# A change to a kernel

A Trainium2 kernel in raw Bass for eight cores. Each change is traced through the code before it is run; then its result is given, and at the end why.

## The inputs

From the reference program:

~~~python
kernel_name = 'mk_sandwich_d1_jaxref_1024_4a10fc'
def setup_inputs(seed: int = 0):
    np.random.seed(seed)
    _w = jnp.asarray
    def _L0_attn_setup():
        import jax, jax.numpy as jnp
        import numpy as np
        B, S, HID = (4, 1024, 1024)
        H, D = (16, 64)
        NEG_INF = -10000000000.0
        def rope_alternate(inputs, position, min_timescale=1.0, max_timescale=10000.0):
            d = inputs.shape[-1]
            half = d // 2
            fraction = 2.0 * jnp.arange(half, dtype=jnp.float32) / d
            timescale = min_timescale * (max_timescale / min_timescale) ** fraction
            sinusoid = position[:, :, None, None] / timescale
            sin, cos = (jnp.sin(sinusoid), jnp.cos(sinusoid))
            first, second = jnp.split(inputs, 2, axis=-1)
            return jnp.concatenate([(first * cos - second * sin).astype(inputs.dtype), (second * cos + first * sin).astype(inputs.dtype)], axis=-1)
        key = jax.random.key(seed)
        k1, k2, k3 = jax.random.split(key, 3)
        x = jax.random.normal(k1, (B, S, HID), dtype=jnp.float32)
        wqkv = jax.random.normal(k2, (HID, 3 * H * D), dtype=jnp.float32) * (1.0 / np.sqrt(HID))
        wo = jax.random.normal(k3, (H * D, HID), dtype=jnp.float32) * (1.0 / np.sqrt(H * D))
        return {'x': x, 'wqkv': wqkv, 'wo': wo}
    _L0_attn_in = _L0_attn_setup()
    def _L0_ffn_setup():
        import jax, jax.numpy as jnp
        import numpy as np
        HIDDEN = 1024
        INNER = 4096
        def _weight_quant(w):
            scale = 1.0 / jnp.clip(jnp.mean(jnp.abs(w)), 1e-05)
            wq = jnp.clip(jnp.round(w * scale), -1.0, 1.0) / scale
            return w + jax.lax.stop_gradient(wq - w)
        def _act_quant(x):
            scale = 127.0 / jnp.clip(jnp.max(jnp.abs(x), axis=-1, keepdims=True), 1e-05)
            xq = jnp.clip(jnp.round(x * scale), -128.0, 127.0) / scale
            return x + jax.lax.stop_gradient(xq - x)
        def _bitlinear(x, w):
            return jnp.einsum('bsi,oi->bso', _act_quant(x), _weight_quant(w))
        key = jax.random.key(seed)
        k0, k1, k2, k3 = jax.random.split(key, 4)
        x = jax.random.normal(k0, (4, 2048, HIDDEN), dtype=jnp.float32)
        w_gate = jax.random.normal(k1, (INNER, HIDDEN), dtype=jnp.float32) / np.sqrt(HIDDEN)
        w_up = jax.random.normal(k2, (INNER, HIDDEN), dtype=jnp.float32) / np.sqrt(HIDDEN)
        w_down = jax.random.normal(k3, (HIDDEN, INNER), dtype=jnp.float32) / np.sqrt(INNER)
        return {'x': x, 'w_gate': w_gate, 'w_up': w_up, 'w_down': w_down}
    _L0_ffn_in = _L0_ffn_setup()
    _d = {
        "L0_attn_x": _L0_attn_in["x"],
        "L0_attn_wqkv": _L0_attn_in["wqkv"],
        "L0_attn_wo": _L0_attn_in["wo"],
        "L0_ffn_w_gate": _L0_ffn_in["w_gate"],
        "L0_ffn_w_up": _L0_ffn_in["w_up"],
        "L0_ffn_w_down": _L0_ffn_in["w_down"],
    }
    _x0 = _d["L0_attn_x"]
    _d["L0_attn_x"] = jax.random.normal(jax.random.fold_in(jax.random.key(seed), 1), (4, 4096, 1024), dtype=_x0.dtype)
    del _x0
    return _d
~~~

## The kernel

This version passes the check below. Parts that the changes do not touch are left out, as marked.

~~~python
import numpy as np
import ml_dtypes
from contextlib import ExitStack
import concourse.bass as bass
import concourse.mybir as mybir
from concourse.bass_utils import run_bass_kernel_spmd
F32 = mybir.dt.float32
BF16 = mybir.dt.bfloat16
FP8 = mybir.dt.float8e4
AF = mybir.ActivationFunctionType
ALU = mybir.AluOpType
AX = mybir.AxisListType.X
B, S, DM, H, DH, INNER = 4, 4096, 1024, 16, 64, 4096
NT = 2048
NKB = S // 128
EPS = 1e-5
MAGIC = 12582912.0
PI = 3.14159274
C1 = 6.28125
C2 = 0.0019353071795864769
# ... lines 21 to 26 stand in the diff
    M_ORDER += chunks[:3] + ([(s_ - 1, None)] if s_ else []) + chunks[3:]
M_ORDER += [(3, None)]
NM = len(M_ORDER)
NG = 40
def rows_at(h, s_):
    return NM * h + M_ORDER.index((s_, None)) + 1
def group(n):
# ... lines 34 to 49 stand in the diff
    x_h = nc.dram_tensor("xp", [S, DM], F32, kind="ExternalInput")
    wk_h = nc.dram_tensor("wk", [DM, DM], F32, kind="ExternalInput")
    wq_h = nc.dram_tensor("wq", [DM, DM], F32, kind="ExternalInput")
    wv_h = nc.dram_tensor("wv", [DM, DM], F32, kind="ExternalInput")
    wo_h = nc.dram_tensor("wo", [DM, DM], F32, kind="ExternalInput")
    wg_h = nc.dram_tensor("wgt", [DM, INNER], F32, kind="ExternalInput")
    wu_h = nc.dram_tensor("wut", [DM, INNER], F32, kind="ExternalInput")
    wd_h = nc.dram_tensor("wdt", [INNER, DM], F32, kind="ExternalInput")
    mask_h = nc.dram_tensor("masks", [128, 512], BF16, kind="ExternalInput")
    pos_h = nc.dram_tensor("pos", [128, 1024], F32, kind="ExternalInput")
    frac_h = nc.dram_tensor("frac", [128, 1], F32, kind="ExternalInput")
    idn_h = nc.dram_tensor("ident", [128, 128], BF16, kind="ExternalInput")
    zero_h = nc.dram_tensor("zeros", [2, NT], BF16, kind="ExternalInput")
    out_h = nc.dram_tensor("out", [NT, DM], F32, kind="ExternalOutput")
# ... lines 64 to 74 stand in the diff
    acc = esP.enter_context(nc.psum_tensor("acc", [128, 512], F32))
    mp = [esP.enter_context(nc.psum_tensor("mp%d" % i, [128, 512], F32))
          for i in range(3)]
    esP.close()
    esP = ExitStack()
    esP.enter_context(nc.psum_tensor("sp_acc", [128, 2560], F32))
    mt = [esP.enter_context(nc.psum_tensor("mt%d" % i, [128, 1024], BF16))
          for i in range(3)]
    esP.close()
    lp = es.enter_context(nc.psum_tensor("lp", [128, 2048], F32))
    cp = es.enter_context(nc.psum_tensor("cp", [128, 1024], F32))
    dp = es.enter_context(nc.psum_tensor("dp", [128, 1024], F32))
    def sbuf(stack, name, shape, dt):
# ... lines 88 to 96 stand in the diff
    cc = sbuf(es, "cc", [128, 2], F32)
    esW = ExitStack()
    wt = sbuf(esW, "wt", [128, 2 * 2048], F32)
    esW.close()
    woS = sbuf(es, "woS", [128, 8 * 1024], BF16)
    esA = ExitStack()
    wkS = sbuf(esA, "wkS", [128, 8 * 1024], BF16)
    wqS = sbuf(esA, "wqS", [128, 8 * 1024], BF16)
    wvS = sbuf(esA, "wvS", [128, 8 * 1024], BF16)
    xin = sbuf(esA, "xin", [128, 4 * 1024], F32)
    xn = sbuf(esA, "xn", [128, 4 * 1024], BF16)
    xnT = sbuf(esA, "xnT", [128, 2 * 4096], BF16)
# ... lines 109 to 126 left out
    wgS = sbuf(es, "wgS", [128, 8 * 4096], FP8)
    wuS = sbuf(es, "wuS", [128, 8 * 4096], FP8)
    wdS = sbuf(es, "wdS", [128, 32 * 1024], FP8)
    w8S = [wgS, wuS, wdS]
# ... lines 131 to 141 stand in the diff
    nm = sbuf(esB, "nm", [128, 4], F32)
    tri = sbuf(esB, "tri", [128, 4 * 66], BF16)
    esB.close()
# ... lines 145 to 169 left out
    esC.close()
    def sem(name):
# ... lines 172 to 183 stand in the diff
    d_wt = [sem("d_wt0"), sem("d_wt1")]
    d_wu = [sem("d_wu0"), sem("d_wu1")]
# ... lines 186 to 191 stand in the diff
    d_wo = sem("d_wo")
    d_ct = [sem("d_ct0"), sem("d_ct1")]
# ... lines 194 to 197 left out
    g_cst = sem("g_cst")
# ... lines 199 to 202 left out
    g_kb = sem("g_kb")
    g_w8 = sem("g_w8")
    g_cn = sem("g_cn")
    g_r1 = sem("g_r1")
    g_r2 = sem("g_r2")
    g_r3 = sem("g_r3")
# ... lines 209 to 214 stand in the diff
    s_silu = sem("s_silu")
    s_qt = sem("s_qt")
    v_mv = sem("v_mv")
    v_xn = sem("v_xn")
    v_kr = sem("v_kr")
    v_qr = sem("v_qr")
    v_rot = sem("v_rot")
    v_wsum = sem("v_wsum")
    v_wsc = sem("v_wsc")
    v_m = sem("v_m")
    v_hl = sem("v_hl")
    v_rl = sem("v_rl")
# ... lines 227 to 236 left out
    v_dr = sem("v_dr")
    v_out = sem("v_out")
# ... lines 239 to 245 stand in the diff
    t_o = sem("t_o")
    t_g = sem("t_g")
    t_u = sem("t_u")
    t_dn = sem("t_dn")
    def weight_src(n):
        wi, r = divmod(n, 16)
        if wi < 2:
            src = w_in[wi].ap()[(r // 2) * 128:(r // 2 + 1) * 128,
                                (r % 2) * 2048:(r % 2 + 1) * 2048]
        else:
            src = w_in[2].ap()[r * 256:(r + 1) * 256, :].rearrange(
                "(a p) f -> p a f", p=128)
        return src, wi, r * 2048
    def wt_half(n):
        if n < 32:
            return wt[:, (n % 2) * 2048:(n % 2 + 1) * 2048]
# ... lines 262 to 282 stand in the diff
            e.wait_ge(v_rot, n + 1)
            if r < 4:
                dst = bass.AP(kt_h, g * 256 * S + c * 512,
                              [[S, 128], [128 * S, 2], [1, 512]])
                src = bass.AP(kst, p * 1024, [[4096, 128], [512, 2], [1, 512]])
            else:
                dst = bass.AP(qt_h, g * 256 * NT + c * 256,
                              [[NT, 128], [128 * NT, 2], [1, 256]])
                src = bass.AP(kst, p * 1024, [[4096, 128], [512, 2], [1, 256]])
            e.dma_start(dst, src).then_inc(d_ks[p], 16)
        for t in range(4):
# ... lines 294 to 309 stand in the diff
            e.wait_ge(d_ks[p], 16 * 2 * NCH)
# ... lines 311 to 317 stand in the diff
            if h >= 3:
                e.wait_ge(t_pv, NG * (h - 2))
            for half in range(2):
                r0 = (2 * g + half) * 128 + j * 32
                e.dma_start(kT[b][half * 32:half * 32 + 32, :],
                            kt_h.ap()[r0:r0 + 32, :]).then_inc(d_k[b], 16)
                e.dma_start(qT[b][half * 32:half * 32 + 32, :],
                            qt_h.ap()[r0:r0 + 32, :]).then_inc(d_k[b], 16)
            e.dma_start(qT[b][64:66, :], zero_h.ap()).then_inc(d_k[b], 16)
        def load_v(p):
# ... lines 328 to 346 stand in the diff
            e.dma_start(rb[:], bass.AP(rl_h, h * NT, [[0, 64], [1, NT]])
                        ).then_inc(d_rb, 16)
        def store_ctx(h):
            e.wait_ge(g_cn, h + 1)
# ... lines 351 to 362 stand in the diff
            sums(h, 1)
            if h > 0:
# ... lines 365 to 370 stand in the diff
                load_v(h // 2 + 2)
        spread(H - 1)
        store_ctx(H - 1)
        e.wait_ge(d_ctx, 16 * H)
# ... lines 375 to 385 left out
        for i in range(-1, 18):
# ... lines 387 to 404 left out
            if 0 <= i < 16:
                if i >= 2:
                    e.wait_ge(t_dn, i - 1)
                for qh in range(4):
                    e.wait_ge(v_hq, 4 * i + qh + 1)
                    e.dma_start_transpose(
                        bass.AP(hqT, (i % 2) * 4096 + qh * 1024,
                                [[8192, 128], [128, 8], [1, 128]]),
                        hq[:, qh * 1024:(qh + 1) * 1024]).then_inc(d_hqT, 16)
        e.wait_ge(d_out[0], 16 * 8)
        e.wait_ge(d_out[1], 16 * 8)
# ... lines 416 to 422 stand in the diff
            e.dma_start(bass.AP(w_s, 0, [[8192, 128], [1024, 8], [1, 1024]]),
                        w.ap().rearrange("(a p) f -> p a f", p=128)
                        ).then_inc(done, 16)
        load_wx(wk_h, wkS, d_wk)
        def rstd(n, mv, o, rs, done):
            e.tensor_scalar(rs[:, o + 1:o + 2], mv[:, o + 1:o + 2], EPS, None,
                            ALU.add).then_inc(g_ve, 1)
            e.wait_ge(g_ve, n + 1)
            e.tensor_tensor(rs[:, o:o + 1], rs[:, o + 1:o + 2], cc[:, 0:1],
                            ALU.pow).then_inc(done, 1)
# ... lines 433 to 439 left out
        for i in range(2):
            a = ang[:, i * 1024:(i + 1) * 1024]
            e.tensor_scalar(a, pos[:], inv[:, 0:1], i * PI / 2, ALU.mult,
                            ALU.add).then_inc(g_an, 1)
            e.wait_ge(g_an, 6 * i + 1)
            e.tensor_scalar(trn[:], a, 0.15915494309189535, MAGIC, ALU.mult,
                            ALU.add).then_inc(g_an, 1)
            e.wait_ge(g_an, 6 * i + 2)
            e.tensor_scalar(tq[:], trn[:], -MAGIC, -C1, ALU.add,
                            ALU.mult).then_inc(g_an, 1)
            e.wait_ge(g_an, 6 * i + 3)
            e.tensor_tensor(a, a, tq[:], ALU.add).then_inc(g_an, 1)
            e.wait_ge(g_an, 6 * i + 4)
            e.tensor_scalar(tq[:], trn[:], -MAGIC, -C2, ALU.add,
                            ALU.mult).then_inc(g_an, 1)
            e.wait_ge(g_an, 6 * i + 5)
            e.tensor_tensor(a, a, tq[:], ALU.add).then_inc(g_an, 1)
# ... lines 457 to 462 left out
        e.wait_ge(t_v, NKB)
        e.wait_ge(s_ve, NKB)
        e.wait_ge(v_rot, 8 * NCH)
        for p in range(4):
# ... lines 467 to 475 stand in the diff
        def load_w(n):
            src = weight_src(n)[0]
# ... lines 478 to 493 stand in the diff
        def divide(h):
# ... lines 495 to 506 stand in the diff
            ternary(3 * h + 1)
            ternary(3 * h + 2)
        e.dma_start(bass.AP(woS, 0, [[8192, 128], [1024, 8], [1, 1024]]),
                    wo_h.ap().rearrange("(p r) f -> r p f", r=128)
                    ).then_inc(d_wo, 16)
        divide(H - 1)
        e.wait_ge(d_ctx, 16 * H)
        for i in range(-1, 18):
# ... lines 515 to 521 left out
            if 0 <= k < 16:
# ... lines 523 to 526 left out
                e.drain()
                e.tensor_tensor(rs3[:, 2:3], rs3[:, 1:2], cc[:, 0:1],
                                ALU.pow)
                e.drain()
                e.tensor_tensor(rs3[:, 0:1], rs3[:, 2:3], sdv[:, o:o + 1],
                                ALU.mult).then_inc(g_r3, 1)
    def program_scalar(e):
        def load_w(n):
            if n >= 2:
                e.wait_ge(s_ws, n - 1)
            e.dma_start(wt_half(n), weight_src(n)[0]).then_inc(d_wt[n % 2], 16)
        def weight_sum(n):
            e.wait_ge(d_wt[n % 2], 16 * (n // 2 + 1))
# ... lines 540 to 547 stand in the diff
            e.dma_start(val_h.ap()[:, t * 1040:(t + 1) * 1040],
                        vst[:, p * 1040:(p + 1) * 1040]).then_inc(d_vs[p], 16)
        def values(t):
            p, j = t % 2, t % 4
            e.wait_ge(t_v, t + 1)
            if t >= 2:
# ... lines 554 to 564 stand in the diff
                         ang[:, i * 1024:(i + 1) * 1024],
# ... lines 566 to 575 left out
        e.wait_ge(g_cst, 1)
# ... lines 577 to 588 stand in the diff
            if h >= 2:
                e.wait_ge(g_cn, h - 1)
            e.activation(st[h % 2][0:65, s_ * 512:(s_ + 1) * 512],
# ... lines 592 to 597 stand in the diff
            e.wait_ge(t_qk, n + 1)
            if n >= 3:
                e.wait_ge(t_pv, n - 2)
            e.activation(
                bass.AP(pt, (n % 3) * 1024 + o,
                        [[3072, 128], [512, 2], [1, 512 - o]]),
                bass.AP(sp, (n % 2) * 1024 + o,
                        [[2048, 128], [512, 2], [1, 512 - o]]),
# ... lines 606 to 611 stand in the diff
            for c in range(8):
# ... lines 613 to 625 left out
    def program_vector(e):
        def stats(t):
# ... lines 628 to 635 left out
            e.drain()
# ... lines 637 to 661 stand in the diff
                e.wait_ge(t_q, 4 * c + j + 1)
# ... lines 663 to 672 stand in the diff
            e.tensor_tensor(a, fs, cs, ALU.mult)
            e.tensor_tensor(b, sf, sn, ALU.mult).then_inc(read, 1)
            if n >= 4:
                e.wait_ge(d_ks[p], 16 * (n // 4))
            e.drain()
# ... lines 678 to 682 left out
            e.drain().then_inc(v_rot, 1)
# ... lines 684 to 686 left out
        for c in range(NCH):
            for r in range(8):
                if c + 1 < NCH and r % 2 == 0:
                    stats(4 * (c + 1) + r // 2)
                if c == 0 and r == 0:
                    e.wait_ge(d_tab, 16 * 32)
# ... lines 693 to 717 stand in the diff
            e.wait_ge(t_m, n + 1)
            if c is None:
                e.tensor_copy(qT[h % 3][64:66, i * 512:(i + 1) * 512],
                              mt[n % 3][64:66, 0:512]).then_inc(v_m, 1)
            else:
                j, s_ = i % 4, i // 4
                w = 512 if i % 2 or c < i // 2 else 256
                if i % 4 == 0 and c == 0:
                    e.drain()
                e.reduce_max(mc[:, j * 8 + c:j * 8 + c + 1],
                             mp[n % 3][:, 0:w], axis=AX).then_inc(v_m, 1)
                if j == 3 and c == i // 2:
                    e.drain()
                    for a in range(2):
                        e.reduce_max(
# ... lines 733 to 735 left out
                            axis=AX, negate=True)
                    e.drain()
                    e.tensor_copy(bass.AP(tri, 64, [[264, 128], [66, 4]]),
                                  nm[:])
                    e.drain()
                    e.tensor_tensor(bass.AP(tri, 65, [[264, 128], [66, 4]]),
# ... lines 742 to 748 stand in the diff
        e.wait_ge(d_ctx, 16 * H)
        def stats_of(src, o, bs, mv, done):
            e.bn_stats(bs[:, 0:6], src[:, o:o + 512])
            e.bn_stats(bs[:, 6:12], src[:, o + 512:o + 1024])
            e.drain()
            e.bn_aggr(mv[:], bs[:]).then_inc(done, 1)
# ... lines 755 to 757 left out
        def front2(j):
# ... lines 759 to 761 left out
            e.tensor_scalar(x1, cp[:], mv1[:, 0:1], rs1[:, 0:1],
                            ALU.subtract, ALU.mult).then_inc(v_or, 1)
            e.wait_ge(d_xr[j % 2], 16 * (j // 2 + 1))
            e.drain()
            e.tensor_add(x1, x1, xr[:, (j % 2) * 1024:(j % 2 + 1) * 1024]
                         ).then_inc(v_x1, 1)
            e.drain()
            stats_of(x1b, o, bs2, mv2, v_mv2)
        def front3(j):
# ... lines 771 to 775 left out
            e.drain()
            e.reduce_max(qs[:, 0:1], zb[:], axis=AX,
                         apply_absolute_value=True)
            e.drain()
            e.tensor_scalar(qs[:, 1:2], qs[:, 0:1], 1e-5, None, ALU.max)
            e.drain()
# ... lines 782 to 784 left out
            e.drain().then_inc(v_sgu, 1)
            e.tensor_scalar(qs[:, 3:4], qs[:, 2:3], 127.0, None, ALU.mult)
            e.drain()
# ... lines 788 to 791 left out
            e.drain()
# ... lines 793 to 797 left out
        def last2(k):
# ... lines 799 to 803 left out
            e.tensor_scalar(ob, dp[:], mv3[:, 0:1], rs3[:, 0:1],
                            ALU.subtract, ALU.mult).then_inc(v_dr, 1)
            e.drain()
            e.tensor_add(ob, ob, x1b[:, (k % 4) * 1024:(k % 4 + 1) * 1024]
                         ).then_inc(v_out, 1)
        def h_chunk(i, c):
# ... lines 810 to 813 left out
            e.scalar_tensor_tensor(
# ... lines 815 to 817 left out
                ALU.mult, ALU.mult).then_inc(v_h, 1)
        def h_max(half):
            e.drain()
# ... lines 821 to 823 left out
        def h_quant(i):
            o = (i % 4) * 2
            e.drain()
            e.tensor_max(hs[:, 2:3], hs[:, 0:1], hs[:, 1:2])
            e.drain()
            e.tensor_scalar(hs[:, 3:4], hs[:, 2:3], 1e-5, None, ALU.max)
            e.drain()
# ... lines 831 to 833 left out
            e.drain()
            e.tensor_scalar(hs[:, 5:6], hs[:, 4:5], 127.0, None,
                            ALU.mult).then_inc(v_hsc, 1)
# ... lines 837 to 840 left out
            for qh in range(4):
                e.wait_ge(s_qt, 4 * i + qh + 1)
                e.tensor_scalar(hq[:, qh * 1024:(qh + 1) * 1024],
                                hbuf[:, qh * 1024:(qh + 1) * 1024],
                                MAGIC, None, ALU.subtract).then_inc(v_hq, 1)
            e.drain()
# ... lines 847 to 871 left out
        for k in (14, 15):
            last1(k)
# ... lines 874 to 930 stand in the diff
            i, c = M_ORDER[r]
            k, q = kT[h % 3], qT[h % 3]
            if n >= 3:
                e.wait_ge(v_m, n - 2)
            if c is None:
                e.wait_ge(v_hl, 4 * h + i + 1)
                for j in range(4):
                    x = e.transpose(mt[n % 3][0:66, j * 128:(j + 1) * 128],
                                    tri[:, j * 66:(j + 1) * 66], idn[:])
                x.then_inc(t_m, 1)
                return
            if r == 0:
# ... lines 943 to 950 stand in the diff
                             start=False, stop=True)
            x.then_inc(t_m, 1)
        def scores(n):
            h, s_, m = group(n)
            k, q = kT[h % 3], qT[h % 3]
            j = max(0, m - 4 * s_)
            if m == 0:
                e.wait_ge(v_m, rows_at(h, s_))
            if n >= 2:
                e.wait_ge(s_exp, n - 1)
            for a in range(2):
# ... lines 962 to 969 stand in the diff
                                 msk[:, a * 128:(a + 1) * 128], start=False,
                                 stop=True)
            x.then_inc(t_qk, 1)
        def context(n):
            h, s_, m = group(n)
            o = max(0, m - 4 * s_) * 128
            if m == 0 and h % 2 == 0 and s_ == 0:
                e.wait_ge(d_v[h // 2 % 2], 16 * (h // 4 + 1))
            if m == 0 and n > 0:
                e.wait_ge(s_ev, 4 * h + s_)
            e.wait_ge(s_exp, n + 1)
            for a in range(2):
# ... lines 982 to 988 stand in the diff
            x.then_inc(t_pv, 1)
# ... lines 990 to 992 left out
        for n in range(NG * H):
            if n + 1 < NG * H:
# ... lines 995 to 1004 left out
        e.wait_ge(s_ev, 4 * H)
# ... lines 1006 to 1017 left out
        def gate_up(ti):
            e.wait_ge(d_xqT, 16 * (ti + 1))
            for c in range(8):
# ... lines 1021 to 1023 left out
                for w, o, done in ((wgS, 0, t_g), (wuS, 1024, t_u)):
# ... lines 1025 to 1031 left out
                    i.then_inc(done, 1)
# ... lines 1033 to 1046 left out
        e.wait_ge(g_w8, NWT)
# ... lines 1048 to 1120 left out
~~~

## The check

Each version is built for the chip and then run in the instruction-level simulator with its race detector on. The run must end, and the outputs must be finite and agree with the reference within bounds. A version can fail by a data race, a semaphore race, a deadlock, NaN or inf, wrong values, a read of memory that it has not written, or a refusal by the build. The simulator fills memory that was never written with NaN and refuses most reads of bytes that still belong to an earlier tile. The race detector takes semaphore waits and drains, with what follows from them, as order. Queue order serves between TensorE's matmuls and transposes, except in the row-tile case below; on another engine it does not order a compute instruction's write after an earlier compute instruction's read, whatever the distance. It also counts as data races, when nothing orders them, two engines on one PSUM bank and 32-partition quadrant, reads included; two matmuls from different row tiles of one tiling mode into one bank and quadrant; and two Pool instructions in which different Q7 cores both read or both write the same 16 partitions, the cores being counted from each operand's start partition. A wait on an engine's compute instruction covers its earlier compute instructions. Most reads of SBUF or PSUM bytes last written under another tensor's name are refused, padding included.

## Change 1, to the kernel above

~~~diff
--- before.py
+++ after.py
@@ -21,6 +21,7 @@
 MASKED = -8e10
 NCH = 8
 NWT = 48
+NWA = 24
 M_ORDER = []
 for s_ in range(4):
     chunks = [(4 * s_ + j, c) for j in range(4) for c in range((4 * s_ + j) // 2 + 1)]
@@ -34,16 +35,21 @@
     h, r = divmod(n, NG)
     s_ = 0 if r < 4 else 1 if r < 12 else 2 if r < 24 else 3
     return h, s_, r - 2 * s_ * (s_ + 1)
+COST = [0.0]
+for r_ in range(NG):
+    s_, m_ = group(r_)[1:]
+    COST.append(COST[-1] + (4.0 if m_ < 4 * s_ else 4.5 - (m_ - 4 * s_)))
 def maxima_at(n):
     h, r = divmod(n, NG)
     if h == 0 and r < 24:
         s_ = group(n)[1]
         a, b, r0, k = rows_at(0, s_), rows_at(0, s_ + 1), 2 * s_ * (s_ + 1), 4 * s_ + 4
-        return a + (b - a) * (r - r0) // k
-    if h == 0:
-        a = rows_at(0, 3)
-        return a + (2 * NM - a) * (r - 24) // 16
-    return min(NM * (h + 1) + NM * r // NG, NM * H)
+    elif h == 0:
+        a, b, r0, k = rows_at(0, 3), 2 * NM, 24, 16
+    else:
+        a, b, r0, k = NM * (h + 1), NM * (h + 2), 0, NG
+    done = (COST[r] - COST[r0]) / (COST[r0 + k] - COST[r0])
+    return min(a + int((b - a) * done), NM * H)
 def build_nc():
     nc = bass.Bass("TRN2", target_bir_lowering=False)
     es = ExitStack()
@@ -64,11 +70,15 @@
     kt_h = nc.dram_tensor("kt", [8 * 128, S], BF16, kind="Internal")
     qt_h = nc.dram_tensor("qt", [8 * 128, NT], BF16, kind="Internal")
     val_h = nc.dram_tensor("v", [128, NKB * 1040], BF16, kind="Internal")
+    ls_h = nc.dram_tensor("ls", [H, NT], F32, kind="Internal")
     rl_h = nc.dram_tensor("rl", [H, NT], F32, kind="Internal")
+    ws_h = nc.dram_tensor("ws", [3, 128], F32, kind="Internal")
     ctx_h = nc.dram_tensor("ctx", [128, 8 * NT], BF16, kind="Internal")
     w_in = [wg_h, wu_h, wd_h]
     esP = ExitStack()
-    pj = esP.enter_context(nc.psum_tensor("pj", [128, 4096], F32))
+    pj = esP.enter_context(nc.psum_tensor("pj", [128, 3072], F32))
+    tp = [esP.enter_context(nc.psum_tensor("tp%d" % i, [128, 1024], BF16))
+          for i in range(2)]
     esP.close()
     esP = ExitStack()
     sp = esP.enter_context(nc.psum_tensor("sp", [128, 2048], F32))
@@ -88,9 +98,10 @@
         return stack.enter_context(nc.sbuf_tensor(name, shape, dt))
     idn = sbuf(es, "idn", [128, 128], BF16)
     msk = sbuf(es, "msk", [128, 512], BF16)
-    onesf = sbuf(es, "onesf", [128, 128], F32)
-    wsum = sbuf(es, "wsum", [128, NWT], F32)
-    wst3 = sbuf(es, "wst3", [128, 4], F32)
+    wsum = sbuf(es, "wsum", [128, NWA + 2 * (NWT - NWA)], F32)
+    wpt = sbuf(es, "wpt", [128, 4], F32)
+    wal = sbuf(es, "wal", [128, 3 * 128], F32)
+    wtot = sbuf(es, "wtot", [128, 4], F32)
     wsc = sbuf(es, "wsc", [128, 4], F32)
     wm = sbuf(es, "wm", [128, 4], F32)
     wm127 = sbuf(es, "wm127", [128, 4], F32)
@@ -131,11 +142,12 @@
     esB = ExitStack()
     kT = [sbuf(esB, "kT%d" % i, [128, S], BF16) for i in range(3)]
     qT = [sbuf(esB, "qT%d" % i, [128, NT], BF16) for i in range(3)]
-    vP = [sbuf(esB, "vP%d" % i, [128, NKB * 130], BF16) for i in range(2)]
+    vP = [sbuf(esB, "vP%d" % i, [128, NKB * 130 + 64], BF16) for i in range(2)]
     pt = sbuf(esB, "pt", [128, 3 * 1024], BF16)
     st = [sbuf(esB, "st%d" % i, [128, NT], F32) for i in range(2)]
-    lg = sbuf(esB, "lg", [128, 512], F32)
-    rg = sbuf(esB, "rg", [128, 512], F32)
+    lg = sbuf(esB, "lg", [128, 2 * 16], F32)
+    rg = sbuf(esB, "rg", [128, 2 * 16], F32)
+    wb = sbuf(esB, "wb", [128, 2 * 2048], F32)
     rb = sbuf(esB, "rb", [64, NT], F32)
     cn = sbuf(esB, "cn", [64, NT], BF16)
     mc = sbuf(esB, "mc", [128, 32], F32)
@@ -172,12 +184,12 @@
         return es.enter_context(nc.semaphore(name))
     d_frac = sem("d_frac")
     d_pos = sem("d_pos")
-    d_cst = sem("d_cst")
+    d_idn = sem("d_idn")
+    d_msk = sem("d_msk")
     d_wk = sem("d_wk")
     d_wq = sem("d_wq")
     d_wv = sem("d_wv")
     d_x = [sem("d_x%d" % i) for i in range(4)]
-    d_xt = [sem("d_xt0"), sem("d_xt1")]
     d_tab = sem("d_tab")
     d_ks = [sem("d_ks%d" % i) for i in range(4)]
     d_vs = [sem("d_vs0"), sem("d_vs1")]
@@ -186,6 +198,10 @@
     d_k = [sem("d_k%d" % i) for i in range(3)]
     d_v = [sem("d_v0"), sem("d_v1")]
     d_l = [sem("d_l0"), sem("d_l1")]
+    d_lg = [sem("d_lg0"), sem("d_lg1")]
+    d_wb = [sem("d_wb0"), sem("d_wb1")]
+    d_wp = sem("d_wp")
+    d_wa = sem("d_wa")
     d_rl = sem("d_rl")
     d_rb = sem("d_rb")
     d_ctx = sem("d_ctx")
@@ -209,6 +225,8 @@
     s_inv = sem("s_inv")
     s_tab = sem("s_tab")
     s_ws = sem("s_ws")
+    s_wb = sem("s_wb")
+    s_xt = sem("s_xt")
     s_ve = sem("s_ve")
     s_exp = sem("s_exp")
     s_ev = sem("s_ev")
@@ -239,7 +257,7 @@
     t_k = sem("t_k")
     t_q = sem("t_q")
     t_v = sem("t_v")
-    t_ws = sem("t_ws")
+    t_tp = sem("t_tp")
     t_m = sem("t_m")
     t_qk = sem("t_qk")
     t_pv = sem("t_pv")
@@ -262,21 +280,13 @@
         return bass.AP(wt, (n % 2) * 2048, [[4096, 128], [1024, 2], [1, 1024]])
     def program_sync(e):
         e.dma_start(frac[:], frac_h.ap()).then_inc(d_frac, 16)
+        e.dma_start(idn[:], idn_h.ap()).then_inc(d_idn, 16)
         def load_x(t):
             if t >= 4:
                 e.wait_ge(v_xn, t - 3)
             e.dma_start(xin[:, (t % 4) * 1024:(t % 4 + 1) * 1024],
                         x_h.ap()[t * 128:(t + 1) * 128, :]
                         ).then_inc(d_x[t % 4], 16)
-        def turn(t):
-            c, j = divmod(t, 4)
-            e.wait_ge(v_xn, t + 1)
-            if c >= 2:
-                e.wait_ge(t_v, 4 * (c - 1))
-            e.dma_start_transpose(
-                bass.AP(xnT, (c % 2) * 4096 + j * 128,
-                        [[8192, 128], [512, 8], [1, 128]]),
-                xn[:, j * 1024:(j + 1) * 1024]).then_inc(d_xt[c % 2], 16)
         def store_rot(n):
             c, r = divmod(n, 8)
             g, p = r % 4, n % 4
@@ -294,16 +304,13 @@
             load_x(t)
         e.dma_start(pos[:], pos_h.ap()).then_inc(d_pos, 16)
         for t in range(4):
-            turn(t)
             load_x(t + 4)
-        e.dma_start(idn[:], idn_h.ap()).then_inc(d_cst, 16)
-        e.dma_start(msk[:], mask_h.ap()).then_inc(d_cst, 16)
+        e.dma_start(msk[:], mask_h.ap()).then_inc(d_msk, 16)
         for c in range(NCH):
             for r in range(8):
                 store_rot(8 * c + r)
                 if r % 2 == 0 and c + 1 < NCH:
                     t = 4 * (c + 1) + r // 2
-                    turn(t)
                     if t + 4 < NKB:
                         load_x(t + 4)
         for p in range(4):
@@ -311,7 +318,7 @@
         e.wait_ge(d_vs[0], 16 * 2 * NCH)
         e.wait_ge(d_vs[1], 16 * 2 * NCH)
         e.wait_ge(t_v, NKB)
-        e.wait_ge(s_ws, NWT)
+        e.wait_ge(s_ws, NWA)
         def load_kq(h):
             g, j = divmod(h, 4)
             b = h % 3
@@ -328,19 +335,34 @@
             if p >= 2:
                 e.wait_ge(t_pv, 2 * NG * (p - 1))
             e.dma_start(
-                bass.AP(vP[p % 2], 0, [[NKB * 130, 128], [130, NKB], [1, 130]]),
+                bass.AP(vP[p % 2], 0, [[NKB * 130 + 64, 128], [130, NKB], [1, 130]]),
                 bass.AP(val_h, p * 130, [[NKB * 1040, 128], [1040, NKB], [1, 130]])
             ).then_inc(d_v[p % 2], 16)
         def sums(h, s_):
             e.wait_ge(s_ev, 4 * h + s_ + 1)
-            e.dma_start(lg[32 * (h % 2) + s_:32 * (h % 2) + s_ + 1, :],
+            e.dma_start(ls_h.ap()[h:h + 1, s_ * 512:(s_ + 1) * 512],
                         st[h % 2][64:65, s_ * 512:(s_ + 1) * 512]
                         ).then_inc(d_l[h % 2], 16)
+        def load_sums(h):
+            p = h % 2
+            e.wait_ge(d_l[p], 64 * (h // 2 + 1))
+            if h >= 2:
+                e.wait_ge(v_rl, h - 1)
+            e.dma_start(lg[:, p * 16:(p + 1) * 16],
+                        bass.AP(ls_h, h * NT, [[16, 128], [1, 16]])
+                        ).then_inc(d_lg[p], 16)
+        def scale_sums(n):
+            e.wait_ge(v_wsum, n + 1)
+            e.dma_start(bass.AP(ws_h, 0, [[1, 128], [128, 3]]), wpt[:, 0:3]
+                        ).then_inc(d_wp, 16)
+            e.wait_ge(d_wp, 16 * (n + 1))
+            e.dma_start(wal[:], bass.AP(ws_h, 0, [[0, 128], [1, 384]])
+                        ).then_inc(d_wa, 16)
         def spread(h):
             e.wait_ge(v_rl, h + 1)
-            r0 = 32 * (h % 2)
-            e.dma_start(bass.AP(rl_h, h * NT, [[512, 4], [1, 512]]),
-                        rg[r0:r0 + 4, :]).then_inc(d_rl, 16)
+            e.dma_start(bass.AP(rl_h, h * NT, [[16, 128], [1, 16]]),
+                        rg[:, (h % 2) * 16:(h % 2) * 16 + 16]
+                        ).then_inc(d_rl, 16)
             e.wait_ge(d_rl, 16 * (h + 1))
             if h > 0:
                 e.wait_ge(g_cn, h)
@@ -351,12 +373,16 @@
             e.dma_start(ctx_h.ap()[(h % 2) * 64:(h % 2) * 64 + 64,
                                    (h // 2) * NT:(h // 2 + 1) * NT],
                         cn[:]).then_inc(d_ctx, 16)
+        e.wait_ge(g_kb, 1)
         load_kq(0)
         load_kq(1)
         load_v(0)
+        scale_sums(0)
         load_kq(2)
         load_v(1)
         for h in range(H):
+            if h == 4:
+                scale_sums(1)
             sums(h, 0)
             if h > 0:
                 spread(h - 1)
@@ -365,6 +391,7 @@
                 store_ctx(h - 1)
             sums(h, 2)
             sums(h, 3)
+            load_sums(h)
             if h + 3 < H:
                 load_kq(h + 3)
             if h % 2 == 1 and h // 2 + 2 < 8:
@@ -416,7 +443,6 @@
     def program_gpsimd(e):
         e.memset(cc[:, 0:1], -0.5)
         e.memset(cc[:, 1:2], MAGIC)
-        e.memset(onesf[:], 1.0)
         e.memset(bass.AP(vst, 64, [[2080, 128], [65, 32], [1, 1]]), 1.0)
         e.drain().then_inc(g_cst, 1)
         def load_wx(w, w_s, done):
@@ -467,9 +493,14 @@
             e.wait_ge(d_ks[p], 16 * 2 * NCH)
         e.wait_ge(d_vs[0], 16 * 2 * NCH)
         e.wait_ge(d_vs[1], 16 * 2 * NCH)
-        e.wait_ge(s_ws, NWT)
+        e.wait_ge(s_ws, NWA)
         for b in range(3):
-            e.memset(kT[b][64:66, :], 1.0)
+            e.memset(kT[b][64:128, :], 1.0)
+            e.drain()
+            e.memset(qT[b][64:128, :], 0.0)
+            e.drain()
+        for b in range(2):
+            e.memset(vP[b][:, NKB * 130:NKB * 130 + 64], 0.0)
             e.drain()
         e.memset(tri[:], 0.0)
         e.drain().then_inc(g_kb, 1)
@@ -478,16 +509,24 @@
             e.dma_start(wt_half(n), src).then_inc(d_wu[n % 2], 16)
         def ternary(n):
             src, wi, o = weight_src(n)
-            w = wt[:, (n % 2) * 2048:(n % 2 + 1) * 2048]
             e.wait_ge(d_wu[n % 2], 16 * (n // 2 + 1))
-            e.tensor_scalar(w, w, wsc[:, wi:wi + 1], MAGIC, ALU.mult, ALU.add)
-            e.drain()
-            e.tensor_scalar(w, w, MAGIC + 1.0, MAGIC - 1.0, ALU.min, ALU.max)
-            e.drain()
-            e.tensor_scalar(w, w, -MAGIC, 1.0, ALU.add, ALU.mult)
-            e.drain()
-            e.tensor_copy(w8S[wi][:, o:o + 2048], w,
-                          saturate=False).then_inc(g_w8, 1)
+            w = [wt[:, i:i + 512] for i in range((n % 2) * 2048,
+                                                 (n % 2) * 2048 + 2048, 512)]
+            for i in range(4):
+                e.tensor_scalar(w[i], w[i], wsc[:, wi:wi + 1], MAGIC,
+                                ALU.mult, ALU.add)
+            e.drain()
+            for i in range(4):
+                e.tensor_scalar(w[i], w[i], MAGIC + 1.0, MAGIC - 1.0, ALU.min,
+                                ALU.max)
+            e.drain()
+            for i in range(4):
+                e.tensor_scalar(w[i], w[i], -MAGIC, 1.0, ALU.add, ALU.mult)
+            e.drain()
+            for i in range(4):
+                x = e.tensor_copy(w8S[wi][:, o + i * 512:o + (i + 1) * 512],
+                                  w[i], saturate=False)
+            x.then_inc(g_w8, 1)
             e.drain()
             if n + 2 < NWT:
                 load_w(n + 2)
@@ -495,12 +534,17 @@
             e.wait_ge(d_rb, 16 * (h + 1))
             if h > 0:
                 e.wait_ge(d_ctx, 16 * h)
-            e.tensor_tensor(cn[:], st[h % 2][0:64, :], rb[:],
-                            ALU.mult).then_inc(g_cn, 1)
+            for i in range(0, NT, 512):
+                x = e.tensor_tensor(cn[:, i:i + 512], st[h % 2][0:64, i:i + 512],
+                                    rb[:, i:i + 512], ALU.mult)
+            x.then_inc(g_cn, 1)
+            e.drain()
         e.wait_ge(v_wsc, 1)
         load_w(0)
         load_w(1)
         for h in range(H):
+            if h == 5:
+                e.wait_ge(v_wsc, 2)
             ternary(3 * h)
             if h > 0:
                 divide(h - 1)
@@ -540,8 +584,18 @@
             e.drain()
             e.activation(wab[:], wt[:, (n % 2) * 2048:(n % 2 + 1) * 2048],
                          AF.Abs, accum_out=wsum[:, n:n + 1]).then_inc(s_ws, 1)
-            if n + 2 < NWT:
+            if n + 2 < NWA:
                 load_w(n + 2)
+        def turned(t):
+            c, j = divmod(t, 4)
+            e.wait_ge(t_tp, t + 1)
+            if c >= 2:
+                e.wait_ge(t_v, 4 * (c - 1))
+            e.activation(
+                bass.AP(xnT, (c % 2) * 4096 + j * 128,
+                        [[8192, 128], [512, 8], [1, 128]]),
+                bass.AP(tp[t % 2], 0, [[1024, 128], [128, 8], [1, 128]]),
+                AF.Copy).then_inc(s_xt, 1)
         def store_v(t):
             p = t % 2
             e.wait_ge(s_ve, t + 1)
@@ -554,11 +608,14 @@
                 e.wait_ge(d_vs[p], 16 * (t // 2))
             e.activation(
                 bass.AP(vst, p * 1040, [[2080, 128], [65, 16], [1, 64]]),
-                bass.AP(pj, j * 1024, [[4096, 128], [64, 16], [1, 64]]),
+                bass.AP(pj, (2 + j) % 3 * 1024,
+                        [[3072, 128], [64, 16], [1, 64]]),
                 AF.Copy).then_inc(s_ve, 1)
         e.wait_ge(d_frac, 16)
         e.activation(inv[:], frac[:], AF.Exp,
                      scale=-9.210340371976184).then_inc(s_inv, 1)
+        for t in range(4):
+            turned(t)
         for i in range(2):
             e.wait_ge(g_red, i + 1)
             e.activation(tab[:, i * 1024:(i + 1) * 1024],
@@ -577,12 +634,16 @@
         load_w(0)
         load_w(1)
         for c in range(NCH):
-            for n in range(6 * c, 6 * c + 6):
-                weight_sum(n)
+            for j in range(3):
+                weight_sum(3 * c + j)
+                if c + 1 < NCH:
+                    turned(4 * c + 4 + j)
             for t in range(4 * c, 4 * c + 4):
                 values(t)
                 if t > 0:
                     store_v(t - 1)
+                if t == 4 * c and c + 1 < NCH:
+                    turned(4 * c + 7)
         store_v(NKB - 1)
         def evacuate(h, s_):
             e.wait_ge(t_pv, NG * h + 2 * (s_ + 1) * (s_ + 2))
@@ -592,6 +653,28 @@
                          acc[0:65, :], AF.Copy).then_inc(s_ev, 1)
         e.wait_ge(d_vs[0], 16 * 2 * NCH)
         e.wait_ge(d_vs[1], 16 * 2 * NCH)
+        def load_wb(n):
+            b = n % 2
+            if n >= NWA + 2:
+                e.wait_ge(s_wb, 2 * (n - NWA) - 2)
+            src, wi, o = weight_src(n)
+            dst = wb[:, b * 2048:(b + 1) * 2048] if n < 32 else \
+                bass.AP(wb, b * 2048, [[4096, 128], [1024, 2], [1, 1024]])
+            e.dma_start(dst, src).then_inc(d_wb[b], 16)
+        def half_sum(x):
+            n, half = NWA + x // 2, x % 2
+            b = n % 2
+            if half == 0:
+                e.wait_ge(d_wb[b], 16 * ((n - NWA) // 2 + 1))
+            w = wb[:, b * 2048 + half * 1024:b * 2048 + (half + 1) * 1024]
+            e.activation(w, w, AF.Abs,
+                         accum_out=wsum[:, NWA + x:NWA + x + 1]
+                         ).then_inc(s_wb, 1)
+            if half == 1 and n + 2 < NWT:
+                load_wb(n + 2)
+        e.wait_ge(g_kb, 1)
+        load_wb(NWA)
+        load_wb(NWA + 1)
         for n in range(NG * H):
             h, s_, m = group(n)
             o = max(0, m - 4 * s_) * 128
@@ -606,6 +689,8 @@
                 AF.Exp, scale=0.125).then_inc(s_exp, 1)
             if m == 0 and n > 0:
                 evacuate(h if s_ else h - 1, (s_ - 1) % 4)
+            if n % 3 == 2 and n // 3 < 2 * (NWT - NWA):
+                half_sum(n // 3)
         evacuate(H - 1, 3)
         for i in range(16):
             e.wait_ge(v_sgu, i + 1)
@@ -637,25 +722,25 @@
             e.bn_aggr(mva[:, p * 2:p * 2 + 2],
                       bsa[:, p * 12:p * 12 + 12]).then_inc(v_mv, 1)
         def normalise(t):
-            p, c = t % 2, t // 4
+            p = t % 2
             x = (t % 4) * 1024
             e.wait_ge(g_rs, t + 1)
-            if c >= 1:
-                e.wait_ge(d_xt[(c - 1) % 2], 64 * ((c - 1) // 2 + 1))
+            if t >= 4:
+                e.wait_ge(t_tp, t - 3)
             e.tensor_scalar(xn[:, x:x + 1024], xin[:, x:x + 1024],
                             mva[:, p * 2:p * 2 + 1], rsa[:, p * 2:p * 2 + 1],
                             ALU.subtract, ALU.mult).then_inc(v_xn, 1)
         def rotate(c, r):
             n, p = 8 * c + r, r % 4
             j = r % 4
+            b = r % 3 * 1024
             if r < 4:
                 e.wait_ge(t_k, 4 * c + j + 1)
                 w, read = 512, v_kr
                 cs = bass.AP(cosT, c * 512, [[S, 128], [0, 2], [1, 512]])
                 sn = bass.AP(sinT, c * 512, [[S, 128], [0, 2], [1, 512]])
-                fs = bass.AP(pj, j * 1024, [[4096, 128], [512, 2], [1, 512]])
-                sf = bass.AP(pj, j * 1024 + 512,
-                             [[4096, 128], [-512, 2], [1, 512]])
+                fs = bass.AP(pj, b, [[3072, 128], [512, 2], [1, 512]])
+                sf = bass.AP(pj, b + 512, [[3072, 128], [-512, 2], [1, 512]])
                 a = bass.AP(t1, 0, [[1024, 128], [512, 2], [1, 512]])
                 b = bass.AP(t2, 0, [[1024, 128], [512, 2], [1, 512]])
             else:
@@ -663,10 +748,10 @@
                 w, read = 256, v_qr
                 cs = bass.AP(cosT, c * 512, [[S, 128], [0, 2], [256, 2], [1, 128]])
                 sn = bass.AP(sinT, c * 512, [[S, 128], [0, 2], [256, 2], [1, 128]])
-                fs = bass.AP(pj, j * 1024,
-                             [[4096, 128], [512, 2], [128, 2], [1, 128]])
-                sf = bass.AP(pj, j * 1024 + 512,
-                             [[4096, 128], [-512, 2], [128, 2], [1, 128]])
+                fs = bass.AP(pj, b,
+                             [[3072, 128], [512, 2], [128, 2], [1, 128]])
+                sf = bass.AP(pj, b + 512,
+                             [[3072, 128], [-512, 2], [128, 2], [1, 128]])
                 a = bass.AP(t1, 0, [[1024, 128], [512, 2], [128, 2], [1, 128]])
                 b = bass.AP(t2, 0, [[1024, 128], [512, 2], [128, 2], [1, 128]])
             e.drain()
@@ -693,25 +778,33 @@
                 rotate(c, r)
                 if c + 1 < NCH and r % 2 == 0:
                     normalise(4 * (c + 1) + r // 2)
-        e.wait_ge(s_ws, NWT)
-        e.reduce_sum(wst3[:, 0:3],
-                     bass.AP(wsum, 0, [[NWT, 128], [16, 3], [1, 16]]),
-                     axis=AX)
-        e.memset(wst3[:, 3:4], 0.0)
-        e.drain().then_inc(v_wsum, 1)
-        e.wait_ge(t_ws, 1)
-        e.tensor_scalar(wm[:], pj[:, 0:4], 1.0 / (INNER * DM), 1e-5, ALU.mult,
-                        ALU.max)
-        e.drain()
-        e.reciprocal(wsc[:], wm[:]).then_inc(v_wsc, 1)
-        e.tensor_scalar(wm127[:], wm[:], 1.0 / 127.0, None, ALU.mult)
+        def weight_scales(n):
+            e.wait_ge(d_wa, 16 * (n + 1))
+            e.reduce_sum(wtot[:, 0:3],
+                         bass.AP(wal, 0, [[384, 128], [128, 3], [1, 128]]),
+                         axis=AX)
+            e.drain()
+            e.tensor_scalar(wm[:, 0:3], wtot[:, 0:3], 1.0 / (INNER * DM),
+                            1e-5, ALU.mult, ALU.max)
+            e.drain()
+            e.reciprocal(wsc[:, 0:3], wm[:, 0:3])
+            e.tensor_scalar(wm127[:, 0:3], wm[:, 0:3], 1.0 / 127.0, None,
+                            ALU.mult)
+            e.drain().then_inc(v_wsc, 1)
+        def partition_sums(cols):
+            for i, (a, b) in enumerate(cols):
+                e.reduce_sum(wpt[:, i:i + 1], wsum[:, a:b], axis=AX)
+            e.drain().then_inc(v_wsum, 1)
+        e.wait_ge(s_ws, NWA)
+        partition_sums(((0, 16), (16, 24), (16, 24)))
         e.wait_ge(g_kb, 1)
         def reciprocals(h):
-            r0 = 32 * (h % 2)
-            e.wait_ge(d_l[h % 2], 64 * (h // 2 + 1))
+            p = h % 2
+            e.wait_ge(d_lg[p], 16 * (h // 2 + 1))
             if h >= 2:
                 e.wait_ge(d_rl, 16 * (h - 1))
-            e.reciprocal(rg[r0:r0 + 4, :], lg[r0:r0 + 4, :]).then_inc(v_rl, 1)
+            e.reciprocal(rg[:, p * 16:(p + 1) * 16],
+                         lg[:, p * 16:(p + 1) * 16]).then_inc(v_rl, 1)
         for n in range(NM * H):
             h, r = divmod(n, NM)
             i, c = M_ORDER[r]
@@ -742,7 +835,14 @@
                                     nm[:],
                                     bass.AP(tri, 64, [[264, 128], [66, 4]]),
                                     ALU.subtract).then_inc(v_hl, 1)
-            if h >= 2 and r == 12:
+            if n == NM:
+                weight_scales(0)
+            if h == 5 and r == 40:
+                e.wait_ge(s_wb, 2 * (NWT - NWA))
+                partition_sums(((0, 16), (16, 40), (40, 72)))
+            if h == 5 and r == 70:
+                weight_scales(1)
+            if h >= 2 and r == 24:
                 reciprocals(h - 2)
         reciprocals(H - 2)
         reciprocals(H - 1)
@@ -874,57 +974,91 @@
             last2(k)
     def program_tensor(e):
         e.wait_ge(d_wk, 16)
+        def turn(t):
+            e.wait_ge(v_xn, t + 1)
+            if t >= 2:
+                e.wait_ge(s_xt, t - 1)
+            for k in range(8):
+                o = (t % 4) * 1024 + k * 128
+                i = e.transpose(tp[t % 2][:, k * 128:(k + 1) * 128],
+                                xn[:, o:o + 128], idn[:])
+            i.then_inc(t_tp, 1)
         def project(w, rhs, o, col, width):
             for k in range(8):
                 i = e.matmul(pj[:, o:o + width],
                              w[:, k * 1024 + col:k * 1024 + col + 128],
                              rhs(k), start=(k == 0), stop=(k == 7))
             return i
+        e.wait_ge(d_idn, 16)
+        for t in range(4):
+            turn(t)
+        e.wait_ge(d_wk, 16)
         for c in range(NCH):
             x0 = (c % 2) * 4096
-            e.wait_ge(d_xt[c % 2], 64 * (c // 2 + 1))
+            e.wait_ge(s_xt, 4 * (c + 1))
             def all_tokens(k):
                 return xnT[:, x0 + k * 512:x0 + (k + 1) * 512]
             def own_tokens(k):
                 return bass.AP(xnT, x0 + k * 512,
                                [[8192, 128], [256, 2], [1, 128]])
-            for g in range(4):
-                if c > 0:
-                    e.wait_ge(s_ve, 4 * (c - 1) + g + 1)
+            def keys(g):
+                if g < 3 and c > 0:
+                    e.wait_ge(s_ve, 4 * (c - 1) + g + 2)
+                elif g == 3:
+                    e.wait_ge(v_kr, 4 * c + 1)
                 for half in range(2):
-                    i = project(wkS, all_tokens, g * 1024 + half * 512,
+                    i = project(wkS, all_tokens, g % 3 * 1024 + half * 512,
                                 g * 256 + half * 128, 512)
                 i.then_inc(t_k, 1)
-            if c == 0:
-                e.wait_ge(d_wq, 16)
-            for g in range(4):
-                e.wait_ge(v_kr, 4 * c + g + 1)
+            def queries(g):
+                if g < 3:
+                    e.wait_ge(v_kr, 4 * c + g + 2)
+                else:
+                    e.wait_ge(v_qr, 4 * c + 1)
                 for half in range(2):
-                    i = project(wqS, own_tokens, g * 1024 + half * 512,
+                    i = project(wqS, own_tokens,
+                                (4 + g) % 3 * 1024 + half * 512,
                                 g * 256 + half * 128, 256)
                 i.then_inc(t_q, 1)
-            if c == 0:
-                e.wait_ge(d_wv, 16)
-            for j in range(4):
-                e.wait_ge(v_qr, 4 * c + j + 1)
+            def values(j):
+                if j < 3:
+                    e.wait_ge(v_qr, 4 * c + j + 2)
+                else:
+                    e.wait_ge(s_ve, 4 * c + 1)
                 for half in range(2):
+                    o = (8 + j) % 3 * 1024 + half * 512
                     for k in range(8):
                         i = e.matmul(
-                            pj[:, j * 1024 + half * 512:
-                               j * 1024 + (half + 1) * 512],
+                            pj[:, o:o + 512],
                             xnT[:, x0 + k * 512 + j * 128:
                                 x0 + k * 512 + (j + 1) * 128],
                             wvS[:, k * 1024 + half * 512:
                                 k * 1024 + (half + 1) * 512],
                             start=(k == 0), stop=(k == 7))
                 i.then_inc(t_v, 1)
-        e.wait_ge(v_wsum, 1)
-        e.wait_ge(g_cst, 1)
+            def turn_next(j):
+                if c + 1 < NCH:
+                    turn(4 * (c + 1) + j)
+            for g in range(3):
+                keys(g)
+            turn_next(0)
+            keys(3)
+            if c == 0:
+                e.wait_ge(d_wq, 16)
+            queries(0)
+            turn_next(1)
+            queries(1)
+            queries(2)
+            turn_next(2)
+            queries(3)
+            if c == 0:
+                e.wait_ge(d_wv, 16)
+            values(0)
+            turn_next(3)
+            for j in range(1, 4):
+                values(j)
         e.wait_ge(s_ve, NKB)
-        e.matmul(pj[:, 0:4], onesf[:], wst3[:], start=True,
-                 stop=True).then_inc(t_ws, 1)
-        e.wait_ge(v_wsc, 1)
-        e.wait_ge(d_cst, 32)
+        e.wait_ge(d_msk, 16)
         e.wait_ge(g_kb, 1)
         def maxima(n):
             h, r = divmod(n, NM)
@@ -943,8 +1077,8 @@
                 e.wait_ge(d_k[h % 3], 80 * (h // 3 + 1))
             last = c == i // 2
             w = 512 if i % 2 or not last else 256
-            x = e.matmul(mp[n % 3][:, 0:w], q[0:66, i * 128:(i + 1) * 128],
-                         k[0:66, c * 512:c * 512 + w], start=True,
+            x = e.matmul(mp[n % 3][:, 0:w], q[:, i * 128:(i + 1) * 128],
+                         k[:, c * 512:c * 512 + w], start=True,
                          stop=not last)
             if last:
                 x = e.matmul(mp[n % 3][:, w - 256:w], idn[:], msk[:, 256:512],
@@ -962,8 +1096,8 @@
                 kb = 2 * m + a
                 o = (n % 2) * 1024 + a * 512
                 x = e.matmul(sp[:, o + j * 128:o + 512],
-                             k[0:66, kb * 128:(kb + 1) * 128],
-                             q[0:66, s_ * 512 + j * 128:(s_ + 1) * 512],
+                             k[:, kb * 128:(kb + 1) * 128],
+                             q[:, s_ * 512 + j * 128:(s_ + 1) * 512],
                              start=True, stop=m < 4 * s_)
                 if m >= 4 * s_:
                     x = e.matmul(sp[:, o + j * 128:o + (j + 1) * 128], idn[:],
@@ -982,7 +1116,7 @@
                 kb = 2 * m + a
                 po = (n % 3) * 1024 + a * 512
                 vo = kb * 130 + (h % 2) * 65
-                x = e.matmul(acc[0:65, o:512], vP[h // 2 % 2][:, vo:vo + 65],
+                x = e.matmul(acc[:, o:512], vP[h // 2 % 2][:, vo:vo + 128],
                              pt[:, po + o:po + 512],
                              start=(m == 0 and a == 0),
                              stop=(m == 4 * s_ + 3 and a == 1))
~~~

### Trace

1. The hunks in order.
- `NWA = 24`; `COST`/`maxima_at` re-pace the maxima.
- DRAM `ls_h`, `ws_h`; `pj` shrinks to 3072 columns (banks 0-5), with `tp[0..1]` in banks 6-7.
- `onesf`/`wst3` go; `wsum` has 72 columns; `wpt`, `wal`, `wtot` are new.
- `vP` gains 64 columns; `lg`/`rg` become [128, 32]; `wb` is new.
- Semaphores: `d_idn`, `d_msk`, `d_lg`, `d_wb`, `d_wp`, `d_wa`, `s_wb`, `s_xt`, `t_tp`; `d_xt`, `d_cst`, `t_ws` go.
- Sync: DMA transposes go; `load_sums` and `scale_sums` arrive.
- GpSimd: larger memsets, `ternary`/`divide` in 512-column pieces, a wait on `v_wsc` 2 at h = 5.
- Scalar: `turned`, `load_wb`, `half_sum`; only 24 `weight_sum`s.
- Vector: `pj` in three slots; `weight_scales(0)` and `(1)`; `partition_sums`.
- Tensor: `turn`, three-slot projections, 128-row scores and context.

2. Do three `pj` slots stay ordered? Writers use g%3, (4+g)%3 and (8+j)%3, readers `r % 3` and `(2 + j) % 3`, which agree. For c = 1, keys(0) takes slot 0, last used by values(1) of c = 0, and waits `s_ve` 2. keys(3) waits `v_kr` 5, the read of keys(0). queries(0), slot 1, waits `v_kr` 6. queries(3), slot 1, waits `v_qr` 5. values(0), slot 2, waits `v_qr` 6, the read of queries(1). values(3) waits `s_ve` 5. In `rotate`, `fs` and `sf` are built before `b` is rebound. All slots are guarded.

3. The turning path. `turn(t)` waits `v_xn` t+1 and `s_xt` t-1, so `tp[t % 2]` has been copied out. `normalise(t)` waits `t_tp` t-3 before reusing the `xn` quarter. `turned(t)` waits `t_v` 4(c-1) before overwriting `xnT`. Could Scalar and Tensor block each other? For c = 0 Tensor runs turn(4), turn(5), turn(6), values(0), turn(7); Scalar runs turned(4..6), values(0), turned(7). The orders match. `keys` waits `s_xt` 4(c+1), at most 32. No cycle.

4. The 128-row operands. `kT[b][64:128]` is 1.0 and `qT[b][64:128]` 0.0, and only rows 64:66 of `qT` change later, so rows 66-127 add zero. The context slice ends at 31*130 + 65 + 128 = 4223 of 4224; the last 64 columns are set to zero. Columns 65-127 reach only unread rows of `acc`. `load_kq`, `load_v` and `load_wb` follow `g_kb`. No unwritten read here.

5. The sums. `load_sums(h)` waits `d_l` 64*(h//2+1); `reciprocals(h)` waits `d_lg`, and `d_rl` 16(h-1) before reusing `rg`. `lg` is reused after `v_rl` h-1. `evacuate(h)` waits `g_cn` h-1, which follows the earlier read of row 64 through `d_rb`, `v_rl`, `d_lg` and `d_l`. Closed.

6. Weight sums. `half_sum(x)` runs at n = 3x+2, the last at n = 143. `load_wb(26)` waits `s_wb` 2, both halves of 24. Columns 16:40 hold weights 16-31 and 40:72 hold 32-47. The first `weight_scales` gives a partial scale for matrix 1 and, from the same columns 16:24, a stand-in for matrix 2, but ternaries 0-14 use only column 0, from the complete columns 0:16. Values are right.

7. Does `scale_sums(1)` hang Sync at h = 4? It needs `v_wsum` 2, posted at Vector h = 5, r = 40. Those maxima (NM = 76) are issued among head 4's groups. They need `load_kq(5)`, issued at Sync h = 2, and `s_wb` 48, from head 3. `reciprocals(3)` at r = 24 needs `load_sums(3)`, already issued. Head 4's evacuations need `g_cn` 3, which is `divide(2)`. Nothing needs Sync's later work, so it advances.

8. Space beside esB, in bytes per partition. Persistent: `idn` 256, `msk` 1024, `wsum` 288, `wal` 1536, small ones 88, `woS` 16384, FP8 weights 98304: 117,880. esB: kT 24576, qT 12288, vP 16896, pt 6144, st 16384, lg/rg 256, wb 16384, rb 8192, cn 4096, mc/nm/tri 672: 105,888. The total is 223,768, under the 229,376 active bytes but over 212,992 if a 16 KiB descriptor scratch is withheld from these names. The printed lines do not show how this build sets that scratch, so a refusal remains a real alternative.

9. Who orders the second write of `wsc`? Vector at h = 5, r = 70 runs `weight_scales(1)`: `e.wait_ge(d_wa, 16 * (n + 1))`, then `e.reciprocal(wsc[:, 0:3], wm[:, 0:3])`, which includes column 0. GpSimd reads `wsc[:, wi:wi + 1]` in every ternary; 0-14 read column 0 after only `v_wsc` 1, and the wait on 2 stands at h = 5.

10. Does something hold Vector until ternary 14 has read? `d_wa` 32 comes from Sync's `scale_sums(1)`, at the top of Sync's h = 4. Sync has by then passed `store_ctx(2)`, a wait on `g_cn` 3, hence GpSimd's `divide(2)` in h = 3, after ternary 9. Evacuations during head 4 also bring only `g_cn` 3. `g_w8` is awaited by Tensor only at the end. Ternaries 10-14 are therefore not before the write.

11. Could ternaries 13 and 14 come after it instead? They follow `divide(3)`, which waits `d_rb` 64 from `spread(3)`, issued in Sync's h = 4 after `scale_sums(1)`. That orders them after `v_wsum` 2 (r = 40) and after the issue of the `wal` load, not after r = 70. Neither direction is ordered. Column 0 gets the same value again, so the numbers would hold; the access pair is still a Vector write against Pool reads. The Trainium skill's big picture says engines run in parallel and synchronise only through semaphores.

12. Remaining places. `wpt` and `ws_h` are rewritten after `weight_scales(0)` has waited `d_wa` 16. `wal` is refilled after `v_wsum` 2, later than its first read. `wsum` is read after `s_ws` 24 and `s_wb` 48. `wt` becomes `woS` after the drain in ternary 47.

13. The forecast. The unordered write of `wsc` column 0 against ternaries 13 and 14 exists on every schedule and should be reported as a data race. A refusal for space would come earlier, but rests on a scratch setting not printed. Hangs and wrong values are unlikely.

Verdict before the run: it fails with a data race (chance of passing: 7 in 100).

### Result

The version was refused by the build.

~~~text
AssertionError: ran out of SBUF while allocating tensor rb (dt.float32[64, 2048]); need 8192B, have 1920B (base=227424, top=229344)
  line 1242, in kernel: nc = build_nc()
  line 151, in build_nc: rb = sbuf(esB, "rb", [64, NT], F32)
  line 98, in sbuf: return stack.enter_context(nc.sbuf_tensor(name, shape, dt))
~~~

## Trying a fix

Step 8 counted esB over the space left beside a 16 KiB scratch; the message agrees: `rb` needs 8192, base is 227424, top 229344. `wb` is dead before ternary 32 first writes `wdS`, so both can share bytes. The `wsc` rewrite of steps 9-11 is mended too.

~~~diff
--- before.py
+++ after.py
@@ -138,4 +138,7 @@
     wgS = sbuf(es, "wgS", [128, 8 * 4096], FP8)
     wuS = sbuf(es, "wuS", [128, 8 * 4096], FP8)
+    esWB = ExitStack()
+    wb = sbuf(esWB, "wb", [128, 2 * 2048], F32)
+    esWB.close()
     wdS = sbuf(es, "wdS", [128, 32 * 1024], FP8)
     w8S = [wgS, wuS, wdS]
@@ -148,5 +151,4 @@
     lg = sbuf(esB, "lg", [128, 2 * 16], F32)
     rg = sbuf(esB, "rg", [128, 2 * 16], F32)
-    wb = sbuf(esB, "wb", [128, 2 * 2048], F32)
     rb = sbuf(esB, "rb", [64, NT], F32)
     cn = sbuf(esB, "cn", [64, NT], BF16)
@@ -788,5 +790,5 @@
                             1e-5, ALU.mult, ALU.max)
             e.drain()
-            e.reciprocal(wsc[:, 0:3], wm[:, 0:3])
+            e.reciprocal(wsc[:, n:3], wm[:, n:3])
             e.tensor_scalar(wm127[:, 0:3], wm[:, 0:3], 1.0 / 127.0, None,
                             ALU.mult)
~~~

Without `wb`, `rb` starts near 211040 and esB ends near 224032, below 229344. `g_kb` orders `wb` after the projections, and `s_wb` 48 through `v_wsc` 2 orders it before ternary 32. The second reciprocal now leaves column 0 alone. The later FFN stack is partly unseen, and the persistent names grew by about 1150 bytes, so a further refusal is the main risk. Chance of passing: 74 in 100.

The patched version was refused by the build.

~~~text
ValueError: Your last dimension for ws ap.ap=[[1, 128], [128, 3]] isn't contiguous! This results in O(n) DMAs for 1 element each. Fix or silence with `dma_start(..., allow_slow_non_contiguous=True)` or `with nc.allow_non_contiguous_dma(reason=...)`, which add [1, 1] padding
  line 1192, in build_nc: @block.sync
  line 1194, in _: program_sync(sync)
  line 382, in program_sync: scale_sums(0)
  line 358, in scale_sums: e.dma_start(bass.AP(ws_h, 0, [[1, 128], [128, 3]]), wpt[:, 0:3]
~~~

### A second try, on top of the first

The run shows the first fault gone: every SBUF name now finds room, and a second refusal that it hid appears, in `scale_sums(0)`. The destination `bass.AP(ws_h, 0, [[1, 128], [128, 3]])` puts partition p's sum i at element 128*i + p. Its last dimension steps 128 elements, while the DMA wants a step of 1, so each of the 384 values would be moved alone. Change 1 added that line. The repair must store each partition's three adjacent `wpt` values as one run: element 3*p + i. The broadcast into `wal` copies all 384 elements in a row and can stay. The `reduce_sum` in `weight_scales` must then walk three matrices at step 1 and 128 partitions at step 3. Silencing the message would keep the scattered pattern. The other printed DMAs that change 1 adds end in step 1.

~~~diff
--- before.py
+++ after.py
@@ -73,5 +73,5 @@
     ls_h = nc.dram_tensor("ls", [H, NT], F32, kind="Internal")
     rl_h = nc.dram_tensor("rl", [H, NT], F32, kind="Internal")
-    ws_h = nc.dram_tensor("ws", [3, 128], F32, kind="Internal")
+    ws_h = nc.dram_tensor("ws", [128, 3], F32, kind="Internal")
     ctx_h = nc.dram_tensor("ctx", [128, 8 * NT], BF16, kind="Internal")
     w_in = [wg_h, wu_h, wd_h]
@@ -356,5 +356,5 @@
         def scale_sums(n):
             e.wait_ge(v_wsum, n + 1)
-            e.dma_start(bass.AP(ws_h, 0, [[1, 128], [128, 3]]), wpt[:, 0:3]
+            e.dma_start(bass.AP(ws_h, 0, [[3, 128], [1, 3]]), wpt[:, 0:3]
                         ).then_inc(d_wp, 16)
             e.wait_ge(d_wp, 16 * (n + 1))
@@ -784,5 +784,5 @@
             e.wait_ge(d_wa, 16 * (n + 1))
             e.reduce_sum(wtot[:, 0:3],
-                         bass.AP(wal, 0, [[384, 128], [128, 3], [1, 128]]),
+                         bass.AP(wal, 0, [[384, 128], [1, 3], [3, 128]]),
                          axis=AX)
             e.drain()
~~~

Both sides of the DMA now end in a run of three. The largest element read by the new reduction is 2 + 3*127 = 383, the last of `wal`, and each matrix still sums its own 128 partition values in the same order. The waits and space are unchanged. What remains is a race or a hang that the two refusals hid; the traced waits, with `wsc` column 0 written once, make that the smaller likelihood. Chance of passing: 80 in 100.

The patched version passed the check.

The pass confirms that the names fit and that the reshaped sums give right values. It cures both refusals and gives up nothing: `v_wsc` 2 already ended the `wb` reads before ternary 32. The `wsc[:, n:3]` line was not tested alone, so the race is not proven by a run; it removes a redundant write and adds no wait. The patched version was not run on a chip.

## Why change 1 failed

A tensor must fit between the allocator's base and top together with everything live beside it. From the printed shapes change 1 adds a net 13,936 bytes: `wb` 16,384, `wal` 1,536, `vP` 256, `wsum` 96 and the small ones 16, less 3,840 on `lg`/`rg` and 512 for `onesf`. The earlier kernel ended at about 226,448, some 2.9 KB below the top, and only that margin protected it.

The second refusal has its own rule: in a raw Bass kernel like this one, a DMA pattern whose last dimension steps over elements is refused unless the kernel allows otherwise. The Trainium skill's DMA page gives the reason: a strided last dimension lowers to one descriptor per element. Before the change the weight sums needed no DMA, since they were added across partitions by the matmul with `onesf`. No program exists for the failing version, so nothing reaches a chip.

The trace in hindsight. Step 8 found the first fault and dropped it. It noted "over 212,992 if a 16 KiB descriptor scratch is withheld", then called the scratch setting unprinted. The Trainium skill's SBUF page states about 208 KiB usable on trn2 after that scratch. By that limit the sum is about 10,800 over, while the earlier kernel would total 209,832 and fit, agreeing with its pass. That the scratch is most of the gap between the printed names and the message's base is likely but not shown, since lines 109 to 126 are left out. Step 13 saw that a refusal would come earlier, yet ranked the race above it.

No step looked at the shape of the DMA into `ws_h`; step 12 checked only when it is rewritten. That was the second refusal.

Steps 9 to 11 name a race on column 0 of `wsc`. The reasoning holds in the printed lines, and ternaries 10 to 12 are no better ordered than 13 and 14, but no run showed it. The patched version does not have it: the second `weight_scales` writes only `wsc[:, n:3]`.

To carry over. When a change adds a large buffer to a nearly full SBUF, add up the tensors live together against roughly 208 KiB per partition on trn2, and compare the same sum for the passing version before ranking any run-time fault. Then read the last dimension of each new DMA pattern: a step other than 1 can be refused as well.
